# AdaLN transformer block: Performer attention and LoRA-expert feed-forward, eight batches

A Trainium2 kernel in raw Bass, and a series of changes to it. Each change is traced through the code, then its result is given.

The kernel first makes a key pass over the eight batches: each compute engine's `keys` runs eight head-pair steps per batch. TensorE projects from `hT` into PSUM banks, ScalarE evacuates the result, VectorE forms the low fp16 parts and the shifted scores, and GpSimd subtracts high parts from fp32 values in `lower`. While batch b runs, the normalized input of batch b + 1 is transposed through bank 6, copied by `h_copy` and completed by `h_lower`; batch 0 also prepares `wq_s`, `wi_s` and `wo2_s` in six slices. A second pass, `iteration`, computes query weights, attention output and the feed-forward layer for each batch. Every engine has its own instruction stream, so in this kernel counting semaphores alone order the engines, and they also order dependent steps on VectorE, ScalarE and GpSimd.

## The inputs

The reference program's inputs, by name, type and shape:

~~~text
L0_attn_x: float32 [8, 512, 256]
L0_attn_Wq: float32 [256, 1024]
L0_attn_Wk: float32 [256, 1024]
L0_attn_Wv: float32 [256, 1024]
L0_attn_Wo: float32 [1024, 256]
L0_attn_bo: float32 [256]
L0_attn_P: float32 [64, 64]
L0_ffn_wi_w: float32 [1024, 256]
L0_ffn_wo_w: float32 [256, 1024]
L0_ffn_lora_As: float32 [8, 16, 256]
L0_ffn_lora_Bs: float32 [8, 1024, 16]
L0_ffn_top_k_indices: int32 [2]
L0_ffn_top_k_values: float32 [2]
L0_c: float32 [8, 256]
L0_wmod: float32 [256, 1536]
~~~

## The kernel

This version passes the check below. Parts that the changes do not touch are left out, as marked.

~~~python
import math
from contextlib import ExitStack
import concourse.bass as bass
from concourse import mybir
F32 = mybir.dt.float32
F16 = mybir.dt.float16
I32 = mybir.dt.int32
ALU = mybir.AluOpType
ACT = mybir.ActivationFunctionType
AX = mybir.AxisListType
RMAX = bass.bass_isa.ReduceOp.max
B, T, D = 8, 512, 256
H, DH, M = 16, 64, 64
F, R, EXP, TOPK = 1024, 16, 8, 2
P = 128
DC = D // P
TC = T // P
PR = H * DH // P
FC = F // P
EPS = 1e-4
LN_EPS = 1e-5
DN = float(DH) ** -0.25
LAST = B - 1
W_UP = 256.0
SQ_UP = 1.0 / 256
KEY_UP = 14
KEY_SHIFT = KEY_UP * math.log(2.0)
ATT_UP = 1024.0
HI, LO = 0, 1
PARTS = ((HI, HI), (HI, LO), (LO, HI))
ZR = 3 * TOPK * R
KEY_BANKS = ((0, 1), (2, 3), 4)
QUERY_BANKS = ((0, 4), (1, 1), 2)
K_BANKS = Y_BANKS = H2_BANKS = (6, 5)
G_BANKS = (2, 6, 5, 6)
FFN_BANKS = (5, 7, 6)
Z_BANK = 2
OUT_BANK = 7
END_BANKS = (0, 1)
KEY_STEPS = (1, 2, 4, 5)
UNITS = {5: (0, 1, 2), 6: (3, 4, 5), 7: (6, 7)}
def build(nc, x, wq, wk, wv, wo, bo, pT, wiT, woT, laT, lbT, idx, val, cT, wmod, out):
    with ExitStack() as ctx:
        def sb(name, shape, dt=F32):
            return ctx.enter_context(nc.sbuf_tensor(name, shape, dt))
        def sem(name):
            return ctx.enter_context(nc.semaphore(name))
# ... lines 48 to 146 left out
        rows_dram = nc.dram_tensor("rows_scratch", (B, 3, D), F32, kind="Internal").ap()
        bank = [ctx.enter_context(nc.psum_tensor(f"bank{i}", [P, 512], F32)) for i in range(8)]
# ... lines 149 to 170 left out
        p_lora = sem("lora_steps")
        w_hi = sem("weight_hi")
        w_up = sem("weight_scaled")
        w_lo = sem("weight_lo")
        s_stat = sem("stats_done")
        s_agg = sem("aggregated")
# ... lines 177 to 251 left out
        def heads(ap):
            return ap.rearrange("p (a m) -> p a m", m=M)
        def live(s, lag, att, wrap):
            return att if s >= lag else wrap
        def ffn_units(s, wrap, late):
            if s == 0:
                return [[(2, 8), (2, 9)] if late else [], [], []]
            at = [[(1, u)] for u in UNITS.get(s, ())] if wrap else []
            return at + [[]] * (3 - len(at))
        def finished(s):
            return () if s == 2 else (3, 2) if s == 3 else (2,)
        def late_weight(k):
            part = slice(k % 2, k % 2 + 1) if k < 4 else slice(FC // 2 * (k % 2), FC // 2 * (k % 2 + 1))
            src, w = ((wq_f, wq_s), (wi_f, wi_s), (wo2_f, wo2_s))[k // 2]
            return src[:, part, :], w[:, HI, part, :], w[:, LO, part, :], s_rest[k // 2]
        @block.sync
        def _(sp):
# ... lines 269 to 277 left out
            sp.dma_start(wi_f, wiT.rearrange("(c p) n -> p c n", p=P)).then_inc(s_rest[1], 16)
            sp.wait_ge(w_lo, 1)
            sp.dma_start(wo2_f, woT.rearrange("(c p) n -> p c n", p=P)).then_inc(s_rest[2], 16)
            sp.wait_ge(s_idx, 16)
# ... lines 282 to 301 left out
            def load_att(i, first=False):
                sp.wait_ge(s_xhat, B) if first else sp.wait_ge(s_yr, 2 * i)
                sp.dma_start(x_in[:, :, :], xv[i]).then_inc(s_x, 16)
                sp.dma_start(row_a[:, :, :].rearrange("p a d -> p (a d)"),
                             rows_dram[bass.ds(i, 1), 0:2, :].rearrange("o a d -> o (a d)").to_broadcast([P, 2 * D])).then_inc(s_rowa, 16)
            def load_gate(j, first=False):
                if not first:
                    sp.wait_ge(s_of, 2 * j)
                sp.dma_start(row_g[:, :], rows_dram[bass.ds(j, 1), 2, :].to_broadcast([P, D])).then_inc(s_rowg, 16)
            def store(j):
                sp.wait_ge(s_of, 2 * j + 2)
                sp.dma_start(ov[j], o_s).then_inc(s_out, 16)
            load_att(0, first=True)
            load_gate(0, first=True)
            load_att(1)
            with sp.Fori(2, B) as i:
                load_att(i)
                store(i - 2)
                load_gate(i - 1)
            store(B - 2)
            load_gate(B - 1)
            store(B - 1)
            sp.wait_ge(s_out, 16 * (B + 1))
        @block.gpsimd
        def _(pool):
            pool.memset(pfeat_f[:, :], 0.0)
            pool.memset(lora_b_f, 0.0).then_inc(c_pool, 1)
            pool.memset(neg_half[:, :], -0.5)
            pool.memset(ctx_bd[:, :, :], 0.0)
            pool.memset(ident[:, :], 0.0).then_inc(c_id0, 1)
            pool.wait_ge(c_id0, 1)
            pool.affine_select(out=ident[:, :], in_=ident[:, :], compare_op=ALU.not_equal, fill=1.0,
                               base=0, pattern=[[-1, P]], channel_multiplier=1).then_inc(c_pool, 1)
            pool.wait_ge(c_pool, 2)
            pool.tensor_copy(ident16[:, :], ident[:, :]).then_inc(c_pool, 1)
            def lower(out, value, hi):
                return pool.tensor_tensor(out, value, hi, ALU.subtract)
            def ln_power(n):
                pool.wait_ge(s_var, n + 1)
                pool.tensor_tensor(rstd[:, :], var_eps[:, :], neg_half[:, :], ALU.pow).then_inc(s_rstd, 1)
            def h_lower(n, c, dst):
                pool.wait_ge(s_hh, 4 * n + 2 * c + 2)
                lower(dst[LO][c], h_f[:, c, :], dst[HI][c]).then_inc(s_hT, 1)
            def x_lower(n, par):
                pool.wait_ge(s_xh, n + 1)
                lower(xhat2[par][:, LO, :, :], xhat[:, :, :], xhat2[par][:, HI, :, :]).then_inc(s_xl, 1)
            def square_lower(n, p):
                pool.wait_ge(s_qh, n + 1)
                lower(sq[p % 2][:, LO, :], sq_f[p % 2][:, :], sq[p % 2][:, HI, :]).then_inc(s_sl, 1)
            def key_lower(u, q):
                pool.wait_ge(s_kh, 4 * u + q + 1)
                lower(kexp[:, LO, 2 * q:2 * q + 2, :, :], scores[:, 2 * q:2 * q + 2, :, :], kexp[:, HI, 2 * q:2 * q + 2, :, :]).then_inc(s_kl if q else s_kl0, 1)
            def batch_max(b):
                pool.wait_ge(s_bm, b + 1)
                pool.tensor_tensor(pool_pad[:, :], neg_half[:, 0:1], neg_half[:, 0:1], ALU.mult)
                pool.partition_all_reduce(bmax_all[:, :], bmax[:, :], P, RMAX).then_inc(s_bma, 1)
            def hT_of(b):
                return [[hT[:, b, s, c, :] for c in range(DC)] for s in range(2)]
            def keys(b, par, has_u, has_next):
                for s in range(PR):
                    if has_u and s == 0:
                        batch_max(b - 1)
                    square_lower(8 * b + s, s)
                    if has_u and s in KEY_STEPS[1:]:
                        key_lower(b - 1, KEY_STEPS.index(s))
                    if not has_u and 1 <= s < 7:
                        src, hi, lo, _ = late_weight(s - 1)
                        pool.wait_ge(w_hi, s + 1)
                        lower(lo, src, hi).then_inc(w_lo, 1)
                    if has_next and s == 3:
                        ln_power(b + 1)
                    if has_next and s in (6, 7):
                        h_lower(b + 1, s - 6, hT_of(b + 1))
                if has_next:
                    x_lower(b + 1, 1 - par)
            ln_power(0)
            h_lower(0, 0, hT_of(0))
            h_lower(0, 1, hT_of(0))
            x_lower(0, 0)
            keys(0, 0, False, True)
            with pool.Fori(0, B // 2 - 1) as h:
                keys(2 * h + 1, 1, True, True)
                keys(2 * h + 2, 0, True, True)
            keys(LAST, 1, True, False)
            batch_max(LAST)
            h2 = [[h2T[:, s, c, :] for c in range(DC)] for s in range(2)]
            def weight_float(m, p):
                pool.wait_ge(s_qr, m + 1)
                pool.tensor_tensor(heads(qk[p % 2]), heads(qk[p % 2]), qrec[p % 2][:, :].unsqueeze(2).to_broadcast([P, 2 * TC, M]),
                                   ALU.mult).then_inc(s_wf, 1)
            def weight_lower(m, p):
                pool.wait_ge(s_wh, m + 1)
                lower(w2[p % 2][:, LO, :], qk[p % 2], w2[p % 2][:, HI, :]).then_inc(s_wl, 1)
            def unit(j, u):
                f = u - 2
                if 0 <= f < FC:
                    pool.wait_ge(s_rh, 8 * j + f + 1)
                    lower(relu_sum[:, LO, f, :], sum_f[f % 2], relu_sum[:, HI, f, :]).then_inc(s_rs, 1)
            def x_plus_row(i, k):
                pool.wait_ge(s_x, 16 * (B + i))
                pool.wait_ge(s_rowa, 16 * i)
                for j in (2 * k, 2 * k + 1):
                    op = pool.tensor_tensor(x_rest[:, j, :], x_in[:, j, :], row_a[:, 1, :], ALU.add)
                op.then_inc(s_xr, 1)
            def iteration(i, att=True, wrap=True, late=True):
                for s in range(PR):
                    m = 8 * i + s
                    units = ffn_units(s, wrap, late)
                    if live(s, 2, att, wrap) and s > 0:
                        weight_lower(m - 2, (s - 2) % PR)
                    if wrap and s == 1:
                        x_plus_row(i, 0)
                    for back, u in units[0]:
                        unit(i - back, u)
                    if live(s, 2, att, wrap) and s == 0:
                        weight_lower(m - 2, (s - 2) % PR)
                    if wrap and s == 3:
                        ln_power(B + i - 1)
                    if wrap and s == 4:
                        for c in range(DC if att else 1):
                            h_lower(B + i - 1, c, h2)
                    if att:
                        square_lower(8 * B + m, s)
                    for back, u in units[1]:
                        unit(i - back, u)
                    if live(s, 1, att, wrap):
                        weight_float(m - 1, (s - 1) % PR)
                    for back, u in units[2]:
                        unit(i - back, u)
                    for q in ({0: (0,), 1: (1, 2), 2: (3,)}.get(s, ()) if not wrap else ()):
                        key_lower(LAST, q)
                    if wrap and s == 1:
                        x_plus_row(i, 1)
            iteration(0, wrap=False, late=False)
            iteration(1, late=False)
            with pool.Fori(2, B) as i:
                iteration(i)
            iteration(B, att=False)
# ... lines 440 to 442 left out
        def _(pe):
            def transpose_x(c, dst):
                for j in range(TC):
                    op = pe.transpose(dst[:, j * P:(j + 1) * P], xhat[:, j, c * P:(c + 1) * P], ident[:, :])
                op.then_inc(s_tr, 1)
            def project(n, p, b, w, banks):
                for a in range(3):
                    st, mv = PARTS[a]
                    for c in range(DC):
                        op = pe.matmul(bank[banks[0][p % 2]][:, :], w[:, st, c, p * P:(p + 1) * P], hT[:, b, mv, c, :],
                                       start=(a == 0 and c == 0), stop=(a == 2 and c == DC - 1))
                op.then_inc(s_pm, 1)
            def score(n, p, banks):
                pe.wait_ge(s_pl, n + 1)
                for j in range(TC):
                    for a in range(3):
                        st, mv = PARTS[a]
                        op = pe.matmul(bank[banks[1][p % 2]][:, j * P:(j + 1) * P], proj[p % 2][:, st, j * P:(j + 1) * P], pfeat[:, mv, :],
                                       start=(a == 0), stop=(a == 2))
                op.then_inc(s_dd, 1)
            def diag(n, p, banks, first):
                pe.wait_ge(s_sl, n + 1)
                if not first:
                    pe.wait_ge(s_sh, n)
                for j in range(TC):
                    for a in (HI, LO):
                        op = pe.matmul(bank[banks[2]][:, 2 * j:2 * j + 2], sq[p % 2][:, a, j * P:(j + 1) * P], head_half[:, :], start=(a == HI), stop=(a == LO))
                op.then_inc(s_dg, 1)
# ... lines 471 to 498 left out
            def contexts(u):
                pe.wait_ge(s_fte, 4 * u + 4)
                for p in range(PR):
                    if p == 4:
                        pe.wait_ge(s_sume, u + 1)
                    for c in range(DC):
                        op = pe.matmul(bank[(7, 5)[p // 4]][:, p % 4 * P:(p % 4 + 1) * P], wv_s[:, c, p * P:(p + 1) * P],
                                       featT[:, c, p * P:(p + 1) * P], start=(c == 0), stop=(c == DC - 1))
                op.then_inc(s_cx, 1)
# ... lines 508 to 522 left out
            pe.wait_ge(p_gate, 1)
            pe.wait_ge(w_lo, 1)
            pe.wait_ge(p_pf, 3)
            pe.wait_ge(c_dve, 2)
            def keys(b, par, has_u, has_next):
                pe.wait_ge(s_hT, 2 * (b + 1))
                for s in range(PR):
                    n = 8 * b + s
                    if has_u or s >= 2:
                        pe.wait_ge(s_pl, n - 1)
                    project(n, s, b, wk_s, KEY_BANKS)
                    if has_u or s >= 2:
                        diag(n - 2, (s - 2) % PR, KEY_BANKS, first=not has_u and s == 2)
                    if has_u or s >= 1:
                        if has_u or s >= 3:
                            pe.wait_ge(s_ss, n - 2)
                        score(n - 1, (s - 1) % PR, KEY_BANKS)
                    if has_u:
                        u = b - 1
                        if s >= 4:
                            features(u, 1 - par, s - 4)
                        if s == 7:
                            sums(u, 1 - par)
                            contexts(u)
                    if has_next and s == 5:
                        pe.wait_ge(s_xhat, b + 2)
                        transpose_x(0, bank[6])
                    if has_next and s == 6:
                        pe.wait_ge(s_hh, 4 * (b + 1) + 2)
                        transpose_x(1, bank[6])
# ... lines 553 to 562 left out
            def value_sums():
                pe.wait_ge(s_sume, B)
                for p in range(PR):
                    for c in range(DC):
                        op = pe.matmul(bank[6][:, p * 2 * B:(p + 1) * 2 * B], wv_s[:, c, p * P:(p + 1) * P], v_in[:, c, :, :], start=(c == 0), stop=(c == DC - 1))
                op.then_inc(s_sv, 1)
            def shift_row():
                pe.wait_ge(s_sve, 1)
                for p in range(PR):
                    op = pe.matmul(bank[6][0:B, 0:D], sa_v[:, p, :], wo_s[:, p, :], start=(p == 0), stop=(p == PR - 1))
                op.then_inc(p_r, 1)
# ... lines 574 to 610 left out
            def weight_transposes(m, p, first):
                pe.wait_ge(s_wl, m + 1)
                if not first:
                    pe.wait_ge(s_w, m)
                for part in range(2):
                    for j in range(TC):
                        op = pe.transpose(tr16[:, part, j * P:(j + 1) * P], w2[p % 2][:, part, j * P:(j + 1) * P], ident16[:, :])
                op.then_inc(s_wt, 1)
            def lora_in(i, att):
                pe.wait_ge(s_hT, 2 * (B + i))
                if att:
                    pe.wait_ge(s_ge, 8 * i + 2)
                for a in range(3):
                    st, mv = PARTS[a]
                    for c in range(DC):
                        op = pe.matmul(bank[Z_BANK][0:ZR, :], lora_a[:, st, c, :, :].rearrange("p g r -> p (g r)"), h2T[:, mv, c, :],
                                       start=(a == 0 and c == 0), stop=(a == 2 and c == DC - 1))
                op.then_inc(s_z, 1)
# ... lines 629 to 680 left out
            def query_projection(i, n, p, first=False):
                pe.wait_ge(s_pl, n - 1)
                if first:
                    pe.wait_ge(s_sh, 8 * B)
                project(n, p, i, wq_s, QUERY_BANKS)
            def iteration(i, att=True, wrap=True, late=True):
                for s in range(PR):
# ... lines 688 to 744 left out
                    if att and s == (4 if wrap else 7):
                        g_mm(i, 3, wrap)
            pe.wait_ge(w_lo, 7)
            pe.wait_ge(p_lora, 3)
            iteration(0, wrap=False, late=False)
            iteration(1, late=False)
            with pe.Fori(2, B) as i:
                iteration(i)
            iteration(B, att=False)
            unit(B, 8, False, True)
            for j in range(TC):
                ffn_out(B + 1, j, last=True)
        @block.scalar
        def _(act):
            act.wait_ge(s_small, 32)
            act.activation(silu_a[:, :, :], c_s[:, :, :], ACT.Exp, scale=-1.0).then_inc(p_exp, 1)
            def weight_hi(src, w, loaded):
                act.wait_ge(loaded, 16)
                act.activation(w, src, ACT.Copy, scale=W_UP).then_inc(w_hi, 1)
            def h_copy(n, c, dst, src, first=False):
                if c == 0:
                    act.wait_ge(s_modc, n + 1)
                    if not first:
                        act.wait_ge(s_hT, 2 * n)
                act.wait_ge(s_tr, 2 * n + c + 1)
                act.activation(dst[HI][c], src[:, :], ACT.Identity, bias=mod_cur[:, c:c + 1], scale=mod_cur[:, 2 + c:3 + c]).then_inc(s_hh, 1)
                act.activation(h_f[:, c, :], src[:, :], ACT.Identity, bias=mod_cur[:, c:c + 1], scale=mod_cur[:, 2 + c:3 + c]).then_inc(s_hh, 1)
            def hT_of(b):
                return [[hT[:, b, s, c, :] for c in range(DC)] for s in range(2)]
            def projection(n, p, banks, early):
                src = bank[banks[0][p % 2]]
                act.wait_ge(s_pm, n + 1)
                if not early:
                    act.wait_ge(s_dd, n - 1)
                act.activation(proj[p % 2][:, HI, :], src[:, :], ACT.Copy, scale=1.0 / W_UP).then_inc(s_pe, 1)
                if not early:
                    act.wait_ge(s_sl, n - 1)
                act.activation(sq_f[p % 2][:, :], src[:, :], ACT.Square, scale=math.sqrt(SQ_UP) / W_UP).then_inc(s_pe, 1)
            def key_exp(u, q):
                if q == 0:
                    act.wait_ge(s_nr, u + 1)
                part = scores[:, 2 * q:2 * q + 2, :, :]
                act.activation(part, part, ACT.Exp, bias=neg_ref[:, :]).then_inc(s_ke, 1)
                act.wait_ge(s_ke, 4 * u + q + 1)
                act.activation(kexp[:, HI, 2 * q:2 * q + 2, :, :], part, ACT.Copy).then_inc(s_kh, 1)
            def feature_copy(u, k):
                half, c = k // 2, k % 2
                act.wait_ge(s_ft, 4 * u + k + 1)
                act.activation(featT[:, c, 512 * half:512 * (half + 1)], bank[7][:, :], ACT.Copy, scale=ca_cur[:, c:c + 1]).then_inc(s_fte, 1)
            def ctx_copy(u):
                act.wait_ge(s_cx, u + 1)
                for q in range(2):
                    for g in range(2):
                        op = act.activation(ctx_raw[g * DH:(g + 1) * DH, u, 4 * q:4 * q + 4, :],
                                            bank[(7, 5)[q]][g * DH:(g + 1) * DH, :].rearrange("p (a m) -> p a m", m=P)[:, :, g * M:(g + 1) * M], ACT.Copy)
                op.then_inc(s_cxe, 1)
            def keys(b, par, has_u, has_next):
                for s in range(PR):
                    if not has_u or s > 0:
                        projection(8 * b + s, s, KEY_BANKS, early=not has_u and s < 2)
                    if has_u and s in KEY_STEPS:
                        key_exp(b - 1, KEY_STEPS.index(s))
                    if has_u and s >= 4:
                        feature_copy(b - 1, s - 4)
                    if has_next and s in (5, 6):
                        h_copy(b + 1, s - 5, hT_of(b + 1), bank[6])
                    if not has_u and 1 <= s < 7:
                        src, hi, _, loaded = late_weight(s - 1)
                        act.wait_ge(loaded, 16)
                        act.activation(src, src, ACT.Copy, scale=W_UP).then_inc(w_up, 1)
                        act.wait_ge(w_up, s)
                        act.activation(hi, src, ACT.Copy).then_inc(w_hi, 1)
                if has_next:
                    projection(8 * (b + 1), 0, KEY_BANKS, early=False)
                if has_u:
                    ctx_copy(b - 1)
            weight_hi(wk_f[:, :, :], wk_s[:, HI, :, :], s_wk)
            h_copy(0, 0, hT_of(0), bank[6], first=True)
            h_copy(0, 1, hT_of(0), bank[7], first=True)
            keys(0, 0, False, True)
            with act.Fori(0, B // 2 - 1) as h:
                keys(2 * h + 1, 1, True, True)
                keys(2 * h + 2, 0, True, True)
            keys(LAST, 1, True, False)
            def keys_rest(s):
                if s == 0:
                    act.wait_ge(s_gm, 1)
                    act.activation(scale_all[:, :], mref[:, :], ACT.Exp, bias=gmax[:, :]).then_inc(s_sc, 1)
                for q in {0: (0, 1), 1: (2, 3)}.get(s, ()):
                    key_exp(LAST, q)
                if 2 <= s < 6:
                    feature_copy(LAST, s - 2)
                if s == 6:
                    ctx_copy(LAST)
            h2 = [[h2T[:, s, c, :] for c in range(DC)] for s in range(2)]
            def unit(i, u, spare=False):
                n = 8 * (i - 1)
                if 0 <= u - 2 < FC and not spare:
                    f = u - 2
                    act.wait_ge(s_rf, n + f + 1)
                    act.activation(relu_sum[:, HI, f, :], sum_f[f % 2], ACT.Copy).then_inc(s_rh, 1)
                if u < FC:
                    act.wait_ge(s_f0, n + u + 1)
                    if spare and u >= 2:
                        act.wait_ge(s_rf, n + u - 1)
                    act.activation(relu0[u % 2], bank[FFN_BANKS[u % 3]][:, :], ACT.Relu, scale=val_abs[:, 0:1]).then_inc(s_r0, 1)
                if 0 <= u - 1 < FC:
                    f = u - 1
                    dst = bank[FFN_BANKS[f % 3]][:, :]
                    act.wait_ge(s_f1, n + f + 1)
                    act.activation(dst, dst, ACT.Relu, scale=val_abs[:, 1:2]).then_inc(s_r1, 1)
            def keep_x1(j):
                act.wait_ge(s_out, 16 * (j + 1))
                act.activation(o_s[:, 2:4, :], x1[:, 2:4, :], ACT.Copy).then_inc(s_oc, 1)
            def weights_hi(m, p, early):
                act.wait_ge(s_wf, m + 1)
                if not early:
                    act.wait_ge(s_wt, m - 1)
                act.activation(w2[p % 2][:, HI, :], qk[p % 2], ACT.Copy).then_inc(s_wh, 1)
            def weights_copy(m, p):
                act.wait_ge(s_wt, m + 1)
                act.activation(attw[:, :, p, :], tr16, ACT.Copy).then_inc(s_w, 1)
            def g_hi(i, p):
                act.wait_ge(s_g, 4 * i + p // 2 + 1)
                act.activation(g_s[:, HI, p, :], bank[G_BANKS[p // 2]][:, (p % 2) * D:(p % 2 + 1) * D], ACT.Copy,
                               scale=k_rec[:, p:p + 1]).then_inc(s_gh, 1)
            def query_exp(n, s):
                part = qexp[(s - 1) % 2][:, :, :]
                act.wait_ge(s_ss, n)
                act.activation(part, part, ACT.Exp).then_inc(s_qe, 1)
            def iteration(i, att=True, wrap=True, late=True):
                for s in range(PR):
# ... lines 877 to 894 left out
                    if wrap and s == 4:
                        h_copy(B + i - 1, 0, h2, bank[H2_BANKS[0]])
                    if att and s == 4:
                        query_exp(n, s)
                    if wrap and s == 4:
                        h_copy(B + i - 1, 1, h2, bank[H2_BANKS[1]])
                    if len(ready) == 2:
                        act.wait_ge(s_y, 2 * i) if wrap else act.wait_ge(s_kl, 3 * B)
# ... lines 903 to 939 left out
        def _(dve):
            def ln_stats(n, src, mod, first=False):
                for j in range(TC):
                    op = dve.bn_stats(stats[:, j, :], src[:, j, :])
                op.then_inc(s_stat, 1)
                if not first:
                    dve.wait_ge(s_hh, 4 * n)
                dve.wait_ge(s_stat, n + 1)
                if not first:
                    dve.tensor_copy(mod_cur[:, :], mod).then_inc(s_modc, 1)
                for j in range(TC):
                    op = dve.bn_aggr(meanvar[:, j, :], stats[:, j, :])
                op.then_inc(s_agg, 1)
                dve.wait_ge(s_agg, n + 1)
                dve.tensor_scalar(var_eps[:, :], meanvar[:, :, 1], LN_EPS, None, ALU.add).then_inc(s_var, 1)
            def ln_apply(n, src, first=False):
                if not first:
                    dve.wait_ge(s_tr, 2 * n)
                dve.wait_ge(s_rstd, n + 1)
                for j in range(TC):
                    op = dve.tensor_scalar(xhat[:, j, :], src[:, j, :], meanvar[:, j, 0:1], rstd[:, j:j + 1], ALU.subtract, ALU.mult)
                op.then_inc(s_xhat, 1)
            def xhat_hi(n, par):
                dve.wait_ge(s_xhat, n + 1)
                dve.tensor_copy(xhat2[par][:, HI, :, :], xhat[:, :, :]).then_inc(s_xh, 1)
            def weight_lo(src, w, k):
                dve.wait_ge(w_hi, k + 1)
                dve.scalar_tensor_tensor(out=w[:, LO, :, :], in0=src, scalar=W_UP, in1=w[:, HI, :, :], op0=ALU.mult, op1=ALU.subtract).then_inc(w_lo, 1)
            def projection_lo(n, p, banks, early):
                dve.wait_ge(s_pe, 2 * n + 2)
                dve.scalar_tensor_tensor(out=proj[p % 2][:, LO, :], in0=bank[banks[0][p % 2]][:, :], scalar=1.0 / W_UP, in1=proj[p % 2][:, HI, :],
                                         op0=ALU.mult, op1=ALU.subtract).then_inc(s_pl, 1)
                if not early:
                    dve.wait_ge(s_dg, n - 1)
                dve.tensor_copy(sq[p % 2][:, HI, :], sq_f[p % 2][:, :]).then_inc(s_qh, 1)
            def score_max(n, p, banks):
                dve.wait_ge(s_dd, n + 1)
                dve.tensor_reduce(mx[:, p, :], heads(bank[banks[1][p % 2]][:, :]), AX.X, ALU.max).then_inc(s_mx, 1)
            def shifted_scores(n, p, dst, banks, query):
                dg = bank[banks[2]][:, 0:2 * TC]
                dve.wait_ge(s_dg, n + 1)
                if query:
                    dve.wait_ge(s_mx, n + 1)
                    dve.tensor_tensor(shift[p % 2][:, :], dg, mx[:, p, :], ALU.add).then_inc(s_sh, 1)
                else:
                    dve.tensor_copy(shift[p % 2][:, :], dg).then_inc(s_sh, 1)
                dve.wait_ge(s_sh, n + 1)
                dve.tensor_tensor(dst.rearrange("p t (a m) -> p (t a) m", m=M), heads(bank[banks[1][p % 2]][:, :]),
                                  shift[p % 2][:, :].unsqueeze(2).to_broadcast([P, 2 * TC, M]), ALU.subtract).then_inc(s_ss, 1)
            def batch_max(b):
                dve.wait_ge(s_mx, 8 * b + 8)
                dve.tensor_reduce(bmax[:, :], mx[:, :, :].rearrange("p a b -> p (a b)"), AX.X, ALU.max).then_inc(s_bm, 1)
            def reference_max(u):
                dve.wait_ge(s_bma, u + 1)
                dve.tensor_copy(ca_cur[:, :], modT[:, u, 2:4])
                dve.tensor_copy(mref[:, bass.ds(u, 1)], bmax_all[:, :])
                dve.tensor_scalar(neg_ref[:, :], bmax_all[:, :], -1.0, KEY_SHIFT, ALU.mult, ALU.add).then_inc(s_nr, 1)
            def sums_copy(u):
                dve.wait_ge(s_sum, u + 1)
                dve.tensor_copy(k_raw[:, u, :], bank[5][:, 0:PR])
                at = v_in[:, :, 0, bass.ds(u, 1)]
                dve.tensor_tensor(at, bank[5][:, PR:PR + DC].unsqueeze(2), ca_cur[:, :].unsqueeze(2), ALU.mult).then_inc(s_sume, 1)
# ... lines 1002 to 1020 left out
            def mod_columns(k):
                mod_ps = bank[5 - k][:, 48 * k:48 * k + 32].rearrange("p (k b) -> p b k", b=B)
                dve.wait_ge(p_mod, k + 1)
                dve.tensor_copy(modT[:, :, 6 * k:6 * k + 2], mod_ps[:, :, 0:2])
                dve.tensor_scalar(modT[:, :, 6 * k + 2:6 * k + 4], mod_ps[:, :, 2:4], 1.0, None, ALU.add).then_inc(p_modT, 1)
                dve.wait_ge(p_modT, k + 1)
# ... lines 1027 to 1037 left out
            dve.wait_ge(p_pf, 2)
            dve.tensor_tensor(pfeat[:, LO, :], pfeat_f[:, :], pfeat[:, HI, :], ALU.subtract).then_inc(p_pf, 1)
            def lora_parts():
                dve.wait_ge(s_rest[3], 16 * 12)
                dve.wait_ge(c_dve, 2)
                dve.tensor_scalar(val_neg[:, :], val_s[:, :], -1.0 / W_UP, None, ALU.mult)
                dve.tensor_scalar(val_sign[:, :], val_s[:, :], 0.0, 2.0, ALU.is_ge, ALU.mult)
                dve.tensor_scalar(lora_first[:, :], lora_b_f[:, 0, :], W_UP, None, ALU.mult)
                dve.tensor_scalar(lora_delta[:, :], lora_b_f[:, 1, :], lora_sign[:, 0:1], None, ALU.mult)
                for g in range(3):
                    op = dve.tensor_scalar(lora_a[:, HI, :, g, :], lora_a_f[:, :, :], W_UP, None, ALU.mult)
                op.then_inc(p_lora, 1)
                dve.wait_ge(p_lora, 1)
                dve.scalar_tensor_tensor(out=val_abs[:, :], in0=val_s[:, :], scalar=1.0 / W_UP, in1=val_neg[:, :], op0=ALU.mult, op1=ALU.max)
                dve.tensor_scalar(val_sign[:, :], val_sign[:, :], -1.0, None, ALU.add)
                r = 2 * TOPK * R
                dve.scalar_tensor_tensor(out=lora_first[r:ZR, :], in0=lora_b_f[r:ZR, 0, :], scalar=W_UP, in1=lora_first[r:ZR, :], op0=ALU.mult, op1=ALU.subtract)
                dve.scalar_tensor_tensor(out=lora_delta[r:ZR, :], in0=lora_b_f[r:ZR, 1, :], scalar=lora_sign[r:ZR, 0:1], in1=lora_delta[r:ZR, :], op0=ALU.mult, op1=ALU.subtract)
                for g in range(3):
                    op = dve.scalar_tensor_tensor(out=lora_a[:, LO, :, g, :], in0=lora_a_f[:, :, :], scalar=W_UP, in1=lora_a[:, HI, :, g, :], op0=ALU.mult, op1=ALU.subtract)
                op.then_inc(p_lora, 1)
                dve.wait_ge(p_lora, 2)
                dve.tensor_tensor(val_pair[:, :], val_sign[:, 0:1], val_sign[:, 1:2], ALU.mult).then_inc(p_lora, 1)
            def gate_values():
                dve.wait_ge(p_gate, 1)
                dve.tensor_scalar(gates, gates_raw[:, :, :], -1.0, None, ALU.mult).then_inc(p_gate, 1)
                dve.wait_ge(p_gate, 2)
                dve.tensor_tensor(gate_abs, gates_raw[:, :, :], gates, ALU.max).then_inc(p_gate, 1)
                dve.wait_ge(p_gate, 3)
                dve.tensor_scalar(gates, gates_raw[:, :, :], 0.0, 2.0, ALU.is_ge, ALU.mult)
                dve.tensor_scalar(gate_abs, gate_abs, 0.25, None, ALU.max).then_inc(p_gate, 1)
                dve.wait_ge(p_gate, 4)
                dve.scalar_tensor_tensor(out=gates_raw[:, :, :], in0=gates, scalar=-1.0, in1=gate_abs, op0=ALU.add, op1=ALU.mult).then_inc(p_gate, 1)
                dve.wait_ge(p_gate, 5)
            def keys(b, par, has_u, has_next):
                for s in range(PR):
                    n = 8 * b + s
                    if has_u and s < 2 or s >= 2 and True:
                        if has_u and s >= 2:
                            dve.wait_ge(s_kl0, b) if s < 4 else dve.wait_ge(s_kl, 3 * (b - 1) + (s - 2) // 2)
                        shifted_scores(n - 2, (s - 2) % PR, scores[:, (s - 2) % PR, :, :], KEY_BANKS, False)
                    if has_u and s == 0:
                        score_max(n - 1, PR - 1, KEY_BANKS)
                        batch_max(b - 1)
                    projection_lo(n, s, KEY_BANKS, early=not has_u and s < 2)
                    if has_u and s == 0:
                        reference_max(b - 1)
                    if s >= 1:
                        if has_u and s == 1:
                            dve.wait_ge(s_bm, b)
                        score_max(n - 1, (s - 1) % PR, KEY_BANKS)
                    if has_u and s == 1:
                        dve.wait_ge(s_kh, 4 * (b - 1) + 1)
                        dve.tensor_tensor(kexp[:, LO, 0:2, :, :], scores[:, 0:2, :, :], kexp[:, HI, 0:2, :, :], ALU.subtract).then_inc(s_kl0, 1)
                    if s >= 2 and not (True):
                        if has_u and s >= 2:
                            dve.wait_ge(s_kl0, b) if s < 4 else dve.wait_ge(s_kl, 3 * (b - 1) + (s - 2) // 2)
                        shifted_scores(n - 2, (s - 2) % PR, scores[:, (s - 2) % PR, :, :], KEY_BANKS, False)
                    if has_next and s == 3:
                        dve.wait_ge(s_x, 16 * (b + 2))
                        ln_stats(b + 1, x_in, modT[:, b + 1, 0:4])
                    if has_next and s == 4:
                        dve.wait_ge(s_xl, b + 1)
                        ln_apply(b + 1, x_in)
                if has_u:
                    sums_copy(b - 1)
                if has_next:
                    xhat_hi(b + 1, 1 - par)
            keys(0, 0, False, True)
            lora_parts()
            gate_values()
            with dve.Fori(0, B // 2 - 1) as h:
                keys(2 * h + 1, 1, True, True)
                keys(2 * h + 2, 0, True, True)
            keys(LAST, 1, True, False)
            score_max(8 * B - 1, PR - 1, KEY_BANKS)
            batch_max(LAST)
            for p in (PR - 2, PR - 1):
                shifted_scores(8 * (B - 1) + p, p, scores[:, p, :, :], KEY_BANKS, False)
            reference_max(LAST)
            dve.wait_ge(s_nr, B)
            dve.tensor_reduce(gmax[:, :], mref[:, :], AX.X, ALU.max, negate=True).then_inc(s_gm, 1)
            def keys_rest(s):
                if s == 5:
                    sums_copy(LAST)
                    dve.tensor_scalar(gate_row[:, 0, :], gates_raw[:, 0, :], 1.0 / ATT_UP, None, ALU.mult)
                    dve.tensor_scalar(gate_row[:, 2, :], gates_raw[:, 1, :], val_sign[0:B, 0:1], 1.0 / W_UP, ALU.mult, ALU.mult)
                elif s == 6:
                    dve.wait_ge(s_sv, 1)
                    v_ps = bank[6][:, 0:2 * B * PR].rearrange("p (a s b) -> p s a b", s=2, b=B)
                    dve.tensor_copy(v_raw[:, :, :].rearrange("p b a -> p a b"), v_ps[:, 0, :, :])
                    dve.tensor_copy(sa_v[:, :, :], v_ps[:, 1, :, :]).then_inc(s_sve, 1)
                elif s == 7:
                    dve.wait_ge(p_r, 1)
                    dve.wait_ge(s_wv, 48)
                    dve.tensor_tensor(gate_sum, bank[6][0:B, 0:D], bo_s[:, :], ALU.add).then_inc(p_gate, 1)
                    dve.wait_ge(p_gate, 6)
                    dve.tensor_tensor(gate_row[:, 1, :], gate_sum, gates_raw[:, 0, :], ALU.mult).then_inc(p_rows, 1)
            def current_k(i):
                dve.wait_ge(s_cur_a, 2 * i + 1)
                dve.tensor_copy(scale_cur[:, :], scale_all[:, bass.ds(i, 1)])
                dve.tensor_copy(k_cur[:, :], k_raw[:, i, :]).then_inc(s_cur_a, 1)
                dve.wait_ge(s_cur_a, 2 * i + 2)
                dve.tensor_scalar(k_cur[:, :], k_cur[:, :], scale_cur[:, 0:1], T * EPS, ALU.mult, ALU.add).then_inc(s_cur_a, 1)
                dve.wait_ge(s_cur_a, 2 * i + 3)
                dve.reciprocal(k_rec[:, :], k_cur[:, :]).then_inc(s_cur, 1)
            def current_contexts(i, first):
                if first:
                    dve.wait_ge(s_sve, 1)
                dve.tensor_scalar(v_cur[:, :], v_raw[:, i, :], EPS, None, ALU.mult).then_inc(s_vc, 1)
                dve.wait_ge(s_vc, i + 1)
                for g in range(2):
                    rows = slice(g * DH, (g + 1) * DH)
                    op = dve.scalar_tensor_tensor(out=ctx_bd[rows, :, g * M:(g + 1) * M], in0=ctx_raw[rows, i, :, :], scalar=scale_cur[rows, 0:1],
                                                  in1=v_cur[rows, :].unsqueeze(2).to_broadcast([DH, PR, M]), op0=ALU.mult, op1=ALU.add)
                op.then_inc(s_bd, 1)
            def query_weights(i, m, p, early):
                dve.wait_ge(s_qe, m + 1)
                if p == 0:
                    dve.wait_ge(s_krc, 2 * i + 2)
                if not early:
                    dve.wait_ge(s_wl, m - 1)
                dve.scalar_tensor_tensor(out=qk[p % 2].rearrange("p (a b) -> p a b", b=P), in0=qexp[p % 2][:, :, :], scalar=EPS,
                                         in1=k_row[:, p * P:(p + 1) * P].unsqueeze(1).to_broadcast([P, TC, P]), op0=ALU.add, op1=ALU.mult).then_inc(s_qk, 1)
                dve.wait_ge(s_qk, m + 1)
                dve.tensor_reduce(qsum[p % 2][:, :], heads(qk[p % 2]), AX.X, ALU.add).then_inc(s_qs, 1)
                dve.wait_ge(s_qs, 2 * m + 1)
                dve.tensor_scalar(qsum[p % 2][:, :], qsum[p % 2][:, :], 1.0 / ATT_UP, None, ALU.mult).then_inc(s_qs, 1)
                dve.wait_ge(s_qs, 2 * m + 2)
# ... lines 1167 to 1203 left out
            def g_lo(i, p):
                dve.wait_ge(s_gh, 8 * i + 2 * (p // 2) + 2)
                dve.scalar_tensor_tensor(out=g_s[:, LO, p, :], in0=bank[G_BANKS[p // 2]][:, (p % 2) * D:(p % 2 + 1) * D],
                                         scalar=k_rec[:, p:p + 1], in1=g_s[:, HI, p, :], op0=ALU.mult, op1=ALU.subtract).then_inc(s_ge, 1)
# ... lines 1208 to 1278 left out
_INS = ["L0_attn_x", "L0_attn_Wq", "L0_attn_Wk", "L0_attn_Wv", "L0_attn_Wo", "L0_attn_bo"]
def kernel(**inputs):
# ... lines 1281 to 1296 left out
    args = [nc.dram_tensor(k, a.shape, mybir.dt.from_np(a.dtype), kind="ExternalInput").ap() for k, a in arrays.items()]
    args.append(nc.dram_tensor("out_x", (B, T, D), F32, kind="ExternalOutput").ap())
# ... lines 1299 to 1301 left out
~~~

## The check

Each version is built for the chip and then run in the instruction-level simulator with its race detector on. The run must end, and the outputs must be finite and agree with the reference within bounds. A version can fail by a data race (a PSUM bank conflict among them), a semaphore race, a deadlock, NaN or inf, wrong values, a read of memory that it has not written, or a refusal by the build. The simulator fills memory that was never written with NaN and refuses most reads of bytes that still belong to an earlier tile.

## Change 1, to the kernel above

~~~diff
--- before.py
+++ after.py
@@ -357,21 +357,27 @@
                 pool.partition_all_reduce(bmax_all[:, :], bmax[:, :], P, RMAX).then_inc(s_bma, 1)
             def hT_of(b):
                 return [[hT[:, b, s, c, :] for c in range(DC)] for s in range(2)]
+            def late_lower(k):
+                src, hi, lo, _ = late_weight(k)
+                pool.wait_ge(w_hi, k + 2)
+                lower(lo, src, hi).then_inc(w_lo, 1)
             def keys(b, par, has_u, has_next):
                 for s in range(PR):
                     if has_u and s == 0:
                         batch_max(b - 1)
+                    if has_next and s == 7:
+                        h_lower(b + 1, 1, hT_of(b + 1))
                     square_lower(8 * b + s, s)
                     if has_u and s in KEY_STEPS[1:]:
                         key_lower(b - 1, KEY_STEPS.index(s))
-                    if not has_u and 1 <= s < 7:
-                        src, hi, lo, _ = late_weight(s - 1)
-                        pool.wait_ge(w_hi, s + 1)
-                        lower(lo, src, hi).then_inc(w_lo, 1)
+                    if not has_u and 1 <= s < 6:
+                        late_lower(s - 1)
                     if has_next and s == 3:
                         ln_power(b + 1)
-                    if has_next and s in (6, 7):
-                        h_lower(b + 1, s - 6, hT_of(b + 1))
+                    if has_next and s == 6:
+                        h_lower(b + 1, 0, hT_of(b + 1))
+                if not has_u:
+                    late_lower(5)
                 if has_next:
                     x_lower(b + 1, 1 - par)
             ln_power(0)
~~~

On GpSimd the late-weight subtraction becomes `late_lower`, whose last call moves after the step loop, and `h_lower` for chunk 1 moves ahead of `square_lower` at step 7. Two things are to be checked: whether `late_lower` pairs each slice with the right `w_hi` count and brings `w_lo` to 7, and whether the `s_hh` count that `h_lower` awaits can arrive before that `square_lower` runs.

`late_lower(k)` takes `src`, `hi` and `lo` from one `late_weight(k)` and waits `w_hi >= k + 2`. ScalarE raises `w_hi` to 1 in `weight_hi` for the key weights, and at step s its slice s - 1 raises it to s + 1, which is k + 2. GpSimd's steps 1 to 5 take k 0 to 4 and the call after the loop takes k 5 at `w_hi >= 7`, raised at ScalarE's step 6 by a block whose own waits are `loaded` and `w_up`, and no printed ScalarE line awaits `w_lo`. The six subtractions follow the one count that `pe.wait_ge(w_lo, 1)` awaits, so `w_lo` ends at 7 with each slice written once.

`h_lower(b + 1, 1, …)` awaits `s_hh >= 4 * (b + 1) + 4`, the second count of `h_copy(b + 1, 1, …)`. ScalarE issues that copy at step 6, before `projection(8 * b + 7, …)`. `square_lower(8 * b + 7, s)` needs `s_qh`, raised after that projection's `s_pe`, so the copy never depended on this square. Steps 6 and 7 still raise `s_hT` once each, two per batch, as `pe.wait_ge(s_hT, 2 * (b + 1))` counts.

Verdict: it passes the check.

Result: the version passed the check.

## Change 2, on top of change 1

~~~diff
--- before.py
+++ after.py
@@ -374,8 +374,8 @@
                         late_lower(s - 1)
                     if has_next and s == 3:
                         ln_power(b + 1)
-                    if has_next and s == 6:
-                        h_lower(b + 1, 0, hT_of(b + 1))
+                    if has_next and s in (6, 7):
+                        h_lower(b + 1, s - 6, hT_of(b + 1))
                 if not has_u:
                     late_lower(5)
                 if has_next:
@@ -1099,6 +1099,10 @@
                         if has_u and s >= 2:
                             dve.wait_ge(s_kl0, b) if s < 4 else dve.wait_ge(s_kl, 3 * (b - 1) + (s - 2) // 2)
                         shifted_scores(n - 2, (s - 2) % PR, scores[:, (s - 2) % PR, :, :], KEY_BANKS, False)
+                    if not has_u and s == 5:
+                        gate_values()
+                    if not has_u and s == 6:
+                        lora_parts()
                     if has_next and s == 3:
                         dve.wait_ge(s_x, 16 * (b + 2))
                         ln_stats(b + 1, x_in, modT[:, b + 1, 0:4])
@@ -1110,8 +1114,6 @@
                 if has_next:
                     xhat_hi(b + 1, 1 - par)
             keys(0, 0, False, True)
-            lora_parts()
-            gate_values()
             with dve.Fori(0, B // 2 - 1) as h:
                 keys(2 * h + 1, 1, True, True)
                 keys(2 * h + 2, 0, True, True)
~~~

GpSimd's `h_lower` after `ln_power` runs at steps 6 and 7 again, the step-7 call ahead of `square_lower` staying, and the vector engine's `gate_values` and `lora_parts` move into steps 5 and 6 of the first batch. Two things are to be checked: whether the `s_rest[3]` count awaited in `lora_parts` arrives without later vector work, and whether `s_hT` rises by exactly two per batch.

`lora_parts` now holds VectorE at step 6 of batch 0 until `s_rest[3]` is 192. The rest of that batch, step 7 and `xhat_hi(1, 1)`, raises `s_sh`, `s_ss`, `s_pl`, `s_qh`, `s_mx` and `s_xh`; no printed wait of the sync engine names any of these, and the version it starts from meets this wait before batch 1. No printed line closes a circle here.

`s_hT` is 2 when batch 0 begins. `h_lower(1, 0, …)` makes it 3, the call ahead of `square_lower` 4, and the call behind it 5. The rise is three, with `hT[:, 1, LO, 1, :]` written twice.

TensorE enters batch 1 on `s_hT >= 4`, at the first of those writes. The fourth matmul of each `project`, `PARTS[1]` with `c` 1, reads that slice. The second write waits only `s_hh >= 8` behind a square that awaited `s_qh >= 8`, and the newest tensor work behind that count is `diag(5, …)`, through `s_dg >= 6`. `project(8, …)` and `project(9, …)` come later, so the write races with their reads.

Verdict: it fails with a data race.

Result: the version failed with a data race.

~~~text
RaceCondition: Single-core race (core 0)
WRITE(hT) without proper synchronization with prior op READ(hT) which is PE instruction #246, but this WRITE is only synchronized with PE instructions through #204.
Prior Instruction I-1131 :  PE Matmult out=[dt.float32@bank1_set:[[512, 128], [1, 512]]] in=[dt.float16@hT_set:R[PE_tmp_1096][[16384, 128], [1, 512]], dt.float16@wk_s_set+1152:[[4096, 128], [1, 128]]] start_tensor_calc=False stop_tensor_calc=False tile_size=(128, 128) tile_position=(0, 0) 
Current Instruction I-242 :  PL TensorTensor wait:S[hT_hi]>=8 out=[dt.float16@hT_set+3584:[[16384, 128], [1, 512]]] in=[dt.float32@h_f_set+512:[[1024, 128], [1, 512]], dt.float16@hT_set+2560:[[16384, 128], [1, 512]]] op=AluOpType.subtract  update:S[hT_ready]++1
~~~

## Change 3, to the kernel above

~~~diff
--- before.py
+++ after.py
@@ -357,6 +357,10 @@
                 pool.partition_all_reduce(bmax_all[:, :], bmax[:, :], P, RMAX).then_inc(s_bma, 1)
             def hT_of(b):
                 return [[hT[:, b, s, c, :] for c in range(DC)] for s in range(2)]
+            def late_lower(k):
+                src, hi, lo, _ = late_weight(k)
+                pool.wait_ge(w_hi, k + 2)
+                lower(lo, src, hi).then_inc(w_lo, 1)
             def keys(b, par, has_u, has_next):
                 for s in range(PR):
                     if has_u and s == 0:
@@ -372,6 +376,8 @@
                         ln_power(b + 1)
                     if has_next and s in (6, 7):
                         h_lower(b + 1, s - 6, hT_of(b + 1))
+                if not has_u:
+                    late_lower(5)
                 if has_next:
                     x_lower(b + 1, 1 - par)
             ln_power(0)
~~~

GpSimd gains a helper `late_lower`, called with 5 after the step loop of the first batch, while the late-weight subtraction inside the loop stays as it was. Two things are to be checked: whether every write to the LO part of `wo2_s` is complete before the tensor engine reads it behind `pe.wait_ge(w_lo, 7)`, and whether `wo2_f` still holds the scaled weights when the call after the loop runs.

For k 5 `late_weight` gives rows 4 to 7 of `wo2_f` and of both parts of `wo2_s`. TensorE awaits one `w_lo` count before `keys`; steps 1 to 6 of GpSimd's loop add six, and `late_lower(5)` makes eight. The loop alone reaches 7, so `pe.wait_ge(w_lo, 7)` does not count the last write.

ScalarE scales `src` in place at step 6 and copies it to `hi`, which makes `w_hi` 7. No printed line writes those rows of `wo2_f` again before the added call, so the call computes the same bytes from the same inputs.

The two writes lack an order. `late_lower(5)` waits `w_hi >= 7`, already awaited at step 6. The waits in between, `s_hh >= 6`, `s_qh >= 8` and `s_hh >= 8`, prove GpSimd finished only through `square_lower(5, 5)`, by `s_sl >= 6`. The Trainium skill's page "GPSIMD Engine Reference" says consecutive instructions are no barrier there. The second write of `wo2_s` races with the first; with equal bytes, only the simulator's rule is broken.

Verdict: it fails with a data race.

Result: the version failed with a data race.

~~~text
RaceCondition: Single-core race (core 0)
WRITE(wo2_s) without proper synchronization with prior op WRITE(wo2_s) which is Pool instruction #30, but this WRITE is only synchronized with Pool instructions through #27.
Prior Instruction I-236 :  PL TensorTensor wait:S[weight_hi]>=7 out=[dt.float16@wo2_s_set+3072:[[4096, 128], [1, 1024]]] in=[dt.float32@featT_set+1024:[[2048, 128], [1, 1024]], dt.float16@wo2_s_set+1024:[[4096, 128], [1, 1024]]] op=AluOpType.subtract  update:S[weight_lo]++1
Current Instruction I-244 :  PL TensorTensor wait:S[weight_hi]>=7 out=[dt.float16@wo2_s_set+3072:[[4096, 128], [1, 1024]]] in=[dt.float32@featT_set+1024:[[2048, 128], [1, 1024]], dt.float16@wo2_s_set+1024:[[4096, 128], [1, 1024]]] op=AluOpType.subtract  update:S[weight_lo]++1
~~~
